# A change to a kernel

A Trainium2 kernel in Tile for eight cores. Each change is traced through the code before it is run; then its result is given, and at the end why.

## The inputs

From the reference program:

~~~python
kernel_name = 'mk_sandwich_d1_jaxref_r8_494994'
~~~

The reference program's inputs, by name, type and shape, before any split over the cores:

~~~text
L0_attn_x: bfloat16 [4, 1024, 128]
L0_attn_w_down_q: bfloat16 [64, 128]
L0_attn_w_down_kv: bfloat16 [64, 128]
L0_attn_w_up_q: bfloat16 [1024, 64]
L0_attn_w_up_k: bfloat16 [1024, 64]
L0_attn_w_up_v: bfloat16 [1024, 64]
L0_attn_w_out: bfloat16 [128, 1024]
L0_attn_ln_scale: bfloat16 [128]
L0_attn_ln_bias: bfloat16 [128]
L0_ffn_router_kernel_DE: bfloat16 [128, 8]
L0_ffn_kernel_gating_EDF: bfloat16 [8, 128, 256]
L0_ffn_kernel_up_EDF: bfloat16 [8, 128, 256]
L0_ffn_kernel_down_EFD: bfloat16 [8, 256, 128]
~~~

## The kernel

This version passes the check below.

~~~python
import numpy as np
from concourse import bass, mybir
dt = mybir.dt
F16, BF, F32 = dt.float16, dt.bfloat16, dt.float32
ACT = mybir.ActivationFunctionType
ALU = mybir.AluOpType
PSUM = bass.MemoryType.PSUM
EPS = 1e-5
NJ = 4
OWN_POS = [0, 1, 6, 7]
PAR_POS = [2, 3, 4, 5]
SEGS = [(256, 256), (0, 128), (128, 128), (512, 256), (768, 256)]
def input_shard_spec():
    return {"L0_attn_x": (("core_a", "core_b"), None, None)}
def _tables():
    inv = 1.0 / 10000.0 ** (np.arange(0, 64, 2, dtype=np.float32) / 64)
    fr = np.outer(np.arange(1024, dtype=np.float32), inv)
    cos = np.concatenate([np.cos(fr), np.cos(fr)], -1)[:, ::2].T
    sin = np.concatenate([np.sin(fr), np.sin(fr)], -1)[:, ::2].T
    C = np.concatenate([cos, cos, cos, cos], 0)
    S = np.concatenate([-sin, sin, -sin, sin], 0)
    tab = np.stack([C, S], 1)
    rope = np.zeros((2, 128, 2, 1024), np.float32)
    for half in range(2):
        for t in range(4):
            own = half * 512 + 4 * np.arange(128) + t
            par = (1 - half) * 512 + 4 * np.arange(128) + t
            rope[half, :, :, OWN_POS[t] * 128 : OWN_POS[t] * 128 + 128] = tab[:, :, own]
            rope[half, :, :, PAR_POS[t] * 128 : PAR_POS[t] * 128 + 128] = tab[:, :, par]
    perm = np.zeros((128, 256), np.float32)
    for h in range(2):
        for i in range(32):
            for two in range(2):
                row = h * 64 + 2 * i + two
                perm[row, h * 64 + two * 32 + i] = 1
                perm[row, 128 + h * 64 + (1 - two) * 32 + i] = 1
    cst = np.concatenate([np.eye(128, dtype=np.float32), perm], 1)
    return rope.astype(np.float16), cst.astype(np.float16)
def kernel(tc, ins, outs):
    nc = tc.nc
    pre = "L0_attn_"
    out = outs[0]
    rope_np, cst_np = _tables()
    rope_d = nc.inline_tensor(rope_np, name="rope_tab")
    cst_d = nc.inline_tensor(cst_np, name="cst_tab")
    x_d = ins[pre + "x"]
    import contextlib
    st = contextlib.ExitStack()
    with st:
        cp = st.enter_context(tc.tile_pool(name="const", bufs=1))
        wp = st.enter_context(tc.tile_pool(name="work", bufs=4))
        pS = st.enter_context(tc.tile_pool(name="pS", bufs=2, space=PSUM))
        pO = st.enter_context(tc.tile_pool(name="pO", bufs=1, space=PSUM))
        pM = st.enter_context(tc.tile_pool(name="pM", bufs=2, space=PSUM))
        pY = st.enter_context(tc.tile_pool(name="pY", bufs=1, space=PSUM))
        snd = [cp.tile([128, 2, 128], F16, name=f"snd{k}") for k in range(2)]
        rcv = [cp.tile([128, 8, 256], F16, name=f"rcv{k}") for k in range(2)]
        mine = cp.tile([128, 4, 128], BF, name="mine")
        PIECES = [(0, 1), (1, 1), (2, 2)]
        every = [cp.tile([128, 8, n * 128], BF, name=f"every{t}") for t, n in PIECES]
        cc = st.enter_context(
            tc.collective(
                replica_groups=[list(range(8))],
                shared_outs=[r[:] for r in rcv] + [e[:] for e in every],
                sems=5,
            )
        )
        st.enter_context(tc.manual_schedule())
        def mm(o, l, r, start=True, stop=True, **kw):
            return nc.tensor.matmul(o, l, r, start=start, stop=stop, **kw)
        def bank(tag="m", dtype=F32):
            if tag == "m":
                return pM.tile([128, 512 if dtype == F32 else 1024], dtype, name="bm", tag="m")
            return {"Y": Y, "pt": Y[:, 256:512].bitcast(F16), "ptb": Y[:, 256:512].bitcast(BF), "ao": Y[:, 128:256], "py": Y[:, 0:128]}[tag]
        Y = pY.tile([128, 512], F32, name="Y")
        held = set()
        def lock(name):
            while name in held:
                yield "hop"
            held.add(name)
        pid = nc.sync.partition_id()
        half = nc.sync.snap(pid & 1)
        ppid = nc.gpsimd.partition_id()
        ph = nc.gpsimd.snap(1 - (ppid & 1))
        pr = nc.s_assert_within(ppid >> 1, 0, 3)
        x_sb = cp.tile([128, 8, 128], BF, name="x_sb")
        cst = cp.tile([128, 384], F16, name="cst")
        rope = cp.tile([128, 2, 1024], F16, name="rope")
        xo = x_d[0, bass.ds(half * 512, 512), :].rearrange("(p t) d -> p t d", t=4)
        xp = x_d[0, bass.ds((1 - half) * 512, 512), :].rearrange("(p t) d -> p t d", t=4)
        nc.sync.dma_start(out=x_sb[:, 0:2, :], in_=xo[:, 0:2, :])
        nc.sync.dma_start(out=x_sb[:, 2:4, :], in_=xp[:, 0:2, :])
        epsh = cp.tile([128, 1], F32, name="epsh")
        nc.vector.memset(epsh[:], float(EPS * EPS / (1.0 + EPS)))
        dummy = cp.tile([128, 1], F32, name="dummy")
        nc.scalar.activation(dummy[:], epsh[:], ACT.Sqrt)
        wdn = cp.tile([128, 128], BF, name="wdn")
        nc.scalar.dma_start(out=cst[:], in_=cst_d[:, :])
        nc.scalar.dma_start(out=wdn[0:64, :], in_=ins[pre + "w_down_q"][:, :])
        nc.scalar.dma_start(out=wdn[64:128, :], in_=ins[pre + "w_down_kv"][:, :])
        sb2 = cp.tile([128, 2], BF, name="sb2")
        nc.scalar.dma_start(out=sb2[:, 0:1], in_=ins[pre + "ln_scale"][:].unsqueeze(1))
        nc.scalar.dma_start(out=sb2[:, 1:2], in_=ins[pre + "ln_bias"][:].unsqueeze(1))
        wqk = cp.tile([128, 4, 128], BF, name="wqk")
        phalf = nc.gpsimd.snap(ppid & 1)
        nc.gpsimd.dma_start(out=wqk[:, :, 0:64], in_=ins[pre + "w_up_q"][bass.ds(phalf * 512, 512), :].rearrange("(t p) c -> p t c", p=128))
        nc.gpsimd.dma_start(out=wqk[:, :, 64:128], in_=ins[pre + "w_up_k"][bass.ds(phalf * 512, 512), :].rearrange("(t p) c -> p t c", p=128))
        nc.sync.dma_start(out=x_sb[:, 4:6, :], in_=xp[:, 2:4, :])
        nc.sync.dma_start(out=x_sb[:, 6:8, :], in_=xo[:, 2:4, :])
        for a in range(2):
            nc.sync.dma_start(
                out=rope[:, :, 512 * a : 512 * a + 512],
                in_=rope_d[bass.ds(half, 1), :, :, 512 * a : 512 * a + 512].rearrange("o p a b -> p (o a) b"),
            )
        cka = cp.tile([128, 8, 65], F16, name="cka")
        ident = cst[:, 0:128]
        perm = cst[:, 128:384]
        identb = cp.tile([128, 128], BF, name="identb")
        nhalf = cp.tile([128, 4], F32, name="nhalf")
        wv = cp.tile([128, 4, 128], BF, name="wv")
        wT = [cp.tile([128, 4, 256], BF, name=f"wT{s}") for s in range(2)]
        kT = [cp.tile([128, 1024], F16, name=f"kT{j}") for j in range(NJ)]
        qT = [cp.tile([128, 4, 2, 256], F16, name=f"qT{j}") for j in range(NJ)]
        nc.vector.memset(wT[0][64:128], 0.0)
        nc.vector.memset(wT[1][0:64], 0.0)
        nc.gpsimd.memset(nhalf[:], -0.5)
        nc.gpsimd.memset(cka[:, :, 64:65], 1.0)
        for j in range(NJ):
            nc.gpsimd.memset(qT[j][64:128, :, 0, :], 0.0)
            nc.gpsimd.memset(qT[j][0:64, :, 1, :], 0.0)
        nc.gpsimd.memset(wv[:], 0.0)
        nc.gpsimd.tensor_copy(identb[:], ident)
        wdT = cp.tile([128, 128], F16, name="wdT")
        sbf = cp.tile([128, 2], F32, name="sbf")
        bet = cp.tile([128, 1], F32, name="bet")
        wdTu = cp.tile([128, 128], BF, name="wdTu")
        def down_weight():
            ps = bank("m")
            mm(ps[:, 0:128], wdn[:], ident)
            nc.scalar.copy(wdTu[:], ps[:, 0:128])
            nc.vector.tensor_copy(sbf[:], sb2[:])
            nc.vector.tensor_scalar(wdT[:], ps[:, 0:128], sbf[:, 0:1], float((1.0 + EPS) ** -0.5), ALU.mult, ALU.mult)
            mm(ps[:, 256:257], wdTu[:], sb2[:, 1:2])
            nc.vector.tensor_copy(bet[:], ps[:, 256:257])
        def up_weights(j2):
            ps = bank("m")
            for k in range(2):
                mm(ps[:, k * 256 : k * 256 + 256], wqk[:, 2 * j2 + k, :], perm)
            for s in range(2):
                r = slice(64 * s, 64 * s + 64)
                nc.scalar.copy(wT[s][r, 2 * j2 : 2 * j2 + 2, :].rearrange("p a b -> p (a b)"), ps[r, :])
        bsx = cp.tile([128, 8, 6], F32, name="bsx")
        mvx = cp.tile([128, 8, 2], F32, name="mvx")
        rh = cp.tile([128, 8], F32, name="rh")
        ry = cp.tile([128, 8], F32, name="ry")
        xn = cp.tile([128, 8, 128], F16, name="xn")
        xnT = cp.tile([128, 1024], F16, name="xnT")
        cT = cp.tile([128, 1024], F16, name="cT")
        def g_stats(g):
            for i in range(4 * g, 4 * g + 4):
                nc.vector.bn_stats(bsx[:, i, :], x_sb[:, i, :])
            for i in range(4 * g, 4 * g + 4):
                nc.vector.bn_aggr(mvx[:, i, :], bsx[:, i, :])
            s = slice(4 * g, 4 * g + 4)
            nc.scalar.activation(rh[:, s], mvx[:, s, 1], ACT.Sqrt, bias=epsh[:, 0:1])
            nc.vector.reciprocal(rh[:, s], rh[:, s])
        def g_norm(g):
            for i in range(4 * g, 4 * g + 4):
                nc.vector.tensor_scalar(xn[:, i, :], x_sb[:, i, :], mvx[:, i, 0:1], rh[:, i : i + 1], ALU.subtract, ALU.mult)
        def g_trans(g):
            pt = bank("pt")
            for i in range(4 * g, 4 * g + 4):
                nc.tensor.transpose(pt[:, (i % 4) * 128 : (i % 4) * 128 + 128], xn[:, i, :], ident)
            nc.scalar.copy(xnT[:, 512 * g : 512 * g + 512], pt)
        def g_lat(g):
            sl = slice(512 * g, 512 * g + 512)
            pc = bank("m")
            mm(pc[:], wdT[:], xnT[:, sl])
            nc.scalar.activation(cT[:, sl], pc[:], ACT.Identity, bias=bet[:, 0:1])
        def g_cka(g):
            pt = bank("pt")
            for i in range(4):
                c0 = 512 * g + i * 128
                nc.tensor.transpose(pt[:, i * 128 : i * 128 + 128], cT[:, c0 : c0 + 128], ident)
            nc.vector.tensor_copy(cka[:, 4 * g : 4 * g + 4, 0:64], pt[:, 0:512].rearrange("p (t c) -> p t c", t=4)[:, :, 64:128])
        ntag = [0]
        def unit(j, isk, u, eng=None, tags=("m", "m", "Y")):
            isk = int(isk)
            cs = slice(256 * u, 256 * u + 256)
            p = bank(tags[ntag[0] % len(tags)])
            ntag[0] += 1
            for s in range(2):
                mm(p[:, 256 * s : 256 * s + 256], wT[isk][:, j, 128 * s : 128 * s + 128], cT[:, cs])
            t = wp.tile([128, 2, 256], F16, name="rp", bufs=4)
            nc.vector.tensor_mul(t[:], p[:].rearrange("p (s c) -> p s c", s=2), rope[:, :, cs])
            e = eng or nc.gpsimd
            e2 = eng or nc.vector
            if isk:
                e.tensor_add(kT[j][:, cs], t[:, 0, :], t[:, 1, :])
            else:
                for h in range(2):
                    r = slice(64 * h, 64 * h + 64)
                    (e, e2)[h].tensor_add(qT[j][r, u, h, :], t[r, 0, :], t[r, 1, :])
        rl_all = cp.tile([128, 8, 8], F32, name="rl_all")
        blocks = []
        for si, (q0, C) in enumerate(SEGS):
            for j in range(NJ):
                nb = 4 if C == 256 else 2
                for b in range(nb):
                    blocks.append((si, q0, C, j, b, nb))
        Sb, Pb, Ob, Onb = {}, {}, {}, {}
        def QK(i):
            if i >= len(blocks):
                return
            si, q0, C, j, b, nb = blocks[i]
            S = Sb[i] = pS.tile([128, 1024], F32, name="S")
            nk = 512 // C
            u, o = q0 // 256, q0 % 256
            for kk in range(nk):
                kt = b * nk + kk
                mm(S[:, kk * 2 * C : kk * 2 * C + 2 * C], kT[j][:, kt * 128 : kt * 128 + 128], qT[j][:, u, :, o : o + C])
        def EXP(i):
            P = Pb[i] = wp.tile([128, 1024], BF, name="P")
            nc.scalar.activation(P[:], Sb.pop(i)[:], ACT.Exp, scale=0.125)
        def PV(i):
            si, q0, C, j, b, nb = blocks[i]
            nk, nq = 512 // C, C // 128
            P = Pb.pop(i)
            if b == 0:
                Ob[0] = pO.tile([128, 512], F32, name="O")
            Ov = Ob[0][:, 0 : 2 * nq * 66].rearrange("p (h t c) -> p h t c", h=2, t=nq)
            for kk in range(nk):
                kt = b * nk + kk
                for h in range(2):
                    for t in range(nq):
                        mm(
                            Ov[:, h, t, 0:65],
                            P[:, (2 * kk + h) * C + t * 128 : (2 * kk + h) * C + t * 128 + 128],
                            cka[:, kt, :],
                            start=(kt == 0 and h == 0 and t == 0),
                            stop=(kt == 7 and h == 1 and t == nq - 1),
                            skip_group_check=True,
                        )
            if b == nb - 1:
                if j == 0:
                    Onb[si] = wp.tile([128, nq, 512], F16, name="On", bufs=3)
                On = Onb[si]
                t0 = q0 // 128
                rl = rl_all[:, t0 : t0 + nq, 2 * j : 2 * j + 2].rearrange("p t h -> p h t")
                nc.vector.reciprocal(rl, Ov[:, :, :, 64])
                nc.vector.tensor_tensor(
                    On[:, :, j * 128 : j * 128 + 128].rearrange("p t (h c) -> p h t c", h=2),
                    Ov[:, :, :, 0:64],
                    rl.unsqueeze(3).to_broadcast([128, 2, nq, 64]),
                    ALU.mult,
                )
        wo = cp.tile([128, 512], BF, name="wo")
        M = cp.tile([128, 4, 128], F16, name="M")
        wr = cp.tile([128, 8], BF, name="wr")
        wg = cp.tile([128, 8, 256], BF, name="wg")
        wu = cp.tile([128, 8, 256], BF, name="wu")
        wdw = cp.tile([128, 8, 2, 128], BF, name="wdw")
        def late_loads():
            for t in (wo[0:1, 0:1], wr[0:1, 0:1], wg[0:1, 0, 0:1], wu[0:1, 0, 0:1], wdw[0:1, 0, 0, 0:1]):
                nc.vector.tensor_copy(t, cT[0:1, 1023:1024])
            nc.sync.dma_start(out=wo[:], in_=ins[pre + "w_out"][:, bass.ds(half * 512, 512)])
            wv_d = ins[pre + "w_up_v"][bass.ds(half * 512, 512), :].rearrange("(t h p) c -> h p t c", h=2, p=64)
            nc.sync.dma_start(out=wv[0:64, :, 0:64], in_=wv_d[0])
            nc.sync.dma_start(out=wv[64:128, :, 64:128], in_=wv_d[1])
            nc.sync.dma_start(out=wr[:], in_=ins["L0_ffn_router_kernel_DE"][:, :])
            nc.sync.dma_start(out=wg[:], in_=ins["L0_ffn_kernel_gating_EDF"][:, :, :].rearrange("e d f -> d e f"))
            nc.sync.dma_start(out=wu[:], in_=ins["L0_ffn_kernel_up_EDF"][:, :, :].rearrange("e d f -> d e f"))
            nc.sync.dma_start(out=wdw[:], in_=ins["L0_ffn_kernel_down_EFD"][:, :, :].rearrange("e (a p) d -> p e a d", p=128))
        y_sb = cp.tile([128, 4, 128], F32, name="y_sb")
        H = "hop"
        def build_M():
            for t in range(4):
                i = OWN_POS[t]
                nc.gpsimd.tensor_scalar(ry[:, t : t + 1], mvx[:, i, 1:2], EPS, None, ALU.add)
            nc.gpsimd.tensor_tensor(ry[:, 0:4], ry[:, 0:4], nhalf[:, 0:4], ALU.pow)
            woT = cp.tile([128, 4, 128], BF, name="woT")
            yield from lock("pt")
            for k in range(4):
                nc.tensor.transpose(bank("ptb")[:, k * 128 : k * 128 + 128], wo[:, k * 128 : k * 128 + 128], identb[:])
            yield H
            nc.vector.tensor_copy(woT[:].rearrange("p a b -> p (a b)"), bank("ptb"))
            held.discard("pt")
            yield H
            ps = bank("m")
            for k in range(4):
                mm(ps[:, k * 128 : k * 128 + 128], wv[:, k, :], woT[:, k, :])
            nc.vector.tensor_copy(M[:].rearrange("p a b -> p (a b)"), ps[:])
            for t in range(4):
                i = OWN_POS[t]
                nc.gpsimd.tensor_scalar(y_sb[:, t, :], x_sb[:, i, :], mvx[:, i, 0:1], ry[:, t : t + 1], ALU.subtract, ALU.mult)
        def out_proj(On, t):
            yield from lock("pt")
            pt = bank("pt")
            for j in range(NJ):
                nc.tensor.transpose(pt[:, j * 128 : j * 128 + 128], On[:, t, j * 128 : j * 128 + 128], ident)
            yield H
            OnT = wp.tile([128, 4, 128], F16, name="OnT")
            nc.vector.tensor_copy(OnT[:].rearrange("p a b -> p (a b)"), pt[:])
            held.discard("pt")
            yield H
            yield from lock("ao")
            ao_ps = bank("ao")
            for j in range(NJ):
                mm(ao_ps[:, 0:128], OnT[:, j, :], M[:, j, :], start=(j == 0), stop=(j == NJ - 1))
            yield H
        def send_partial(On, k):
            for t in range(2):
                yield from out_proj(On, t)
                nc.vector.tensor_copy(snd[k][:, t, :], bank("ao"))
                held.discard("ao")
                yield 200
            inc = cc.remote_dma_broadcast_einops(rcv[k][:], snd[k][:].rearrange("p t d -> p (t d)"), remote_sem=cc.sems[k], repeat="R p f -> S p R f")
            cc.wait_inc(cc.sems[k], inc, acquire=[rcv[k][:]])
        def add_partial(yr, t, n):
            r = rcv[t // 2][:].rearrange("p (a b) f -> p a b f", b=2)
            c = (t % 2) * 128
            rv = r[:, bass.ds(pr, 1), bass.ds(ph, 1), c : c + n * 128]
            y3 = y_sb[:, t : t + n, :].rearrange("p t d -> p (t d)")
            nc.gpsimd.tensor_add(yr[:].rearrange("p t d -> p (t d)").unsqueeze(1).unsqueeze(1), y3.unsqueeze(1).unsqueeze(1), rv)
        def publish(k):
            t, n = PIECES[k]
            sem = cc.sems[2 + k]
            inc = cc.remote_dma_broadcast_einops(every[k][:], mine[:, t : t + n, :].rearrange("p t d -> p (t d)"), remote_sem=sem, repeat="R p f -> S p R f")
            cc.wait_inc(sem, inc, acquire=[every[k][:]])
        def store(k):
            t, n = PIECES[k]
            ov = out[:, :, :].flatten_outer_dims().rearrange("(r p t) d -> p r t d", r=8, p=128)
            nc.sync.dma_start(out=ov[:, :, t : t + n, :], in_=every[k][:].rearrange("p r (t d) -> p r t d", t=n))
        def ln_rstd(src, res):
            bs = wp.tile([128, 6], F32, name="bs")
            mv = wp.tile([128, 2], F32, name="mv", bufs=8)
            r = wp.tile([128, 1], F32, name="r", bufs=8)
            nc.vector.bn_stats(bs[:], src)
            yield 200
            nc.vector.bn_aggr(mv[:], bs[:])
            yield 100
            nc.vector.tensor_scalar(r[:], mv[:, 1:2], EPS, None, ALU.add)
            nc.gpsimd.tensor_tensor(r[:], r[:], nhalf[:, 0:1], ALU.pow)
            res[:] = [mv[:, 0:1], r[:]]
            yield H
            yield H
        def tail(On, ti, t):
            yr = wp.tile([128, 1, 128], F32, name="yr")
            add_partial(yr, t, 1)
            yield from out_proj(On, ti)
            ao = wp.tile([128, 128], F32, name="ao")
            nc.vector.tensor_add(ao[:], bank("ao"), yr[:, 0, :])
            held.discard("ao")
            yield 200
            st_ = []
            yield from ln_rstd(ao[:], st_)
            x1 = wp.tile([128, 128], F32, name="x1")
            nc.vector.tensor_scalar(x1[:], ao[:], st_[0], st_[1], ALU.subtract, ALU.mult)
            yield 256
            nc.vector.tensor_add(x1[:], x1[:], x_sb[:, OWN_POS[t], :])
            yield 200
            yield from ln_rstd(x1[:], st_)
            th = wp.tile([128, 128], F16, name="th")
            nc.vector.tensor_scalar(th[:], x1[:], st_[0], st_[1], ALU.subtract, ALU.mult)
            yield H
            yield from lock("pt")
            pt = bank("pt")
            nc.tensor.transpose(pt[:, 0:128], th[:], ident)
            yield H
            tT = wp.tile([128, 128], F16, name="tT")
            nc.vector.tensor_copy(tT[:], pt[:, 0:128])
            held.discard("pt")
            yield H
            yield from lock("ao")
            mm(bank("ao")[:, 0:8], tT[:], wr[:])
            W = wp.tile([128, 8], F32, name="W")
            def router():
                yield H
                lg = wp.tile([128, 8], F32, name="lg")
                nc.vector.tensor_copy(lg[:], bank("ao")[:, 0:8])
                held.discard("ao")
                yield 70
                srt = wp.tile([128, 8], F32, name="srt")
                nc.vector.max(srt[:], lg[:])
                yield 70
                nm = wp.tile([128, 1], F32, name="nm")
                nc.vector.tensor_scalar(nm[:], srt[:, 0:1], -1.0, None, ALU.mult)
                yield H
                ex = wp.tile([128, 8], F32, name="ex")
                sm = wp.tile([128, 1], F32, name="sm")
                nc.scalar.activation(ex[:], srt[:], ACT.Exp, bias=nm[:, 0:1], accum_out=sm[:, 0:1])
                yield H
                d = wp.tile([128, 1], F32, name="d")
                nc.vector.reciprocal(sm[:], sm[:])
                yield 70
                nc.vector.scalar_tensor_tensor(d[:], ex[:, 1:2], -1.0, sm[:], ALU.add, ALU.mult)
                yield H
                tt = wp.tile([128, 1], F32, name="tt")
                nc.scalar.activation(tt[:], d[:], ACT.Tanh, scale=-0.5)
                yield H
                w2 = wp.tile([128, 2], F32, name="w2")
                W2 = wp.tile([128, 8], F32, name="W2")
                nc.vector.tensor_scalar(w2[:, 0:1], tt[:], -0.25, 0.25, ALU.mult, ALU.add)
                nc.vector.tensor_scalar(w2[:, 1:2], tt[:], 0.5, None, ALU.mult)
                yield 140
                nc.vector.tensor_scalar(W2[:], lg[:], srt[:, 1:2], w2[:, 0:1], ALU.is_ge, ALU.mult)
                nc.vector.tensor_scalar(W[:], lg[:], srt[:, 0:1], w2[:, 1:2], ALU.is_equal, ALU.mult)
                yield 140
                nc.vector.tensor_add(W[:], W[:], W2[:])
                yield H
                state["w"] = True
            state = {}
            bg.append(router())
            yield from lock("experts")
            acc = wp.tile([128, 128], F32, name="acc")
            pgu, tg, hh = {}, {}, {}
            for e in range(9):
                if e < 8:
                    p = pgu[e] = bank("m")
                    for f in range(2):
                        mm(p[:, f * 128 : f * 128 + 128], wg[:, e, f * 128 : f * 128 + 128], tT[:])
                    for f in range(2):
                        mm(p[:, 256 + f * 128 : 384 + f * 128], wu[:, e, f * 128 : f * 128 + 128], tT[:])
                    tg[e] = wp.tile([128, 256], F16, name="tg")
                    nc.scalar.activation(tg[e][:], p[:, 0:256], ACT.Tanh, scale=0.5)
                if e >= 1:
                    p, t_ = pgu.pop(e - 1), tg.pop(e - 1)
                    nc.vector.scalar_tensor_tensor(t_[:], t_[:], 1.0, p[:, 0:256], ALU.add, ALU.mult)
                    yield 330
                    hh[e - 1] = wp.tile([128, 256], F16, name="hh", bufs=9)
                    nc.vector.tensor_mul(hh[e - 1][:], t_[:], p[:, 256:512])
                    yield 330
                yield H
            while not state.get("w"):
                yield H
            pys = []
            acc1 = wp.tile([128, 128], F32, name="acc1")
            for a in range(3):
                if a < 2:
                    pys.append(bank("m"))
                    for n in range(4 * a, 4 * a + 4):
                        for f in range(2):
                            mm(pys[a][:, (n % 4) * 128 : (n % 4) * 128 + 128], hh[n][:, f * 128 : f * 128 + 128], wdw[:, n, f, :], start=(f == 0), stop=(f == 1))
                if a > 0:
                    for n in range(4 * a - 4, 4 * a):
                        py = pys[a - 1][:, (n % 4) * 128 : (n % 4) * 128 + 128]
                        ac = (acc, acc1)[n % 2]
                        if n < 2:
                            nc.vector.tensor_scalar(ac[:], py, W[:, n : n + 1], None, ALU.mult)
                        else:
                            nc.vector.scalar_tensor_tensor(ac[:], py, W[:, n : n + 1], ac[:], ALU.mult, ALU.add)
                        yield 263
                if a < 2:
                    yield H
            nc.vector.tensor_add(acc[:], acc[:], acc1[:])
            yield H
            held.discard("experts")
            yield from ln_rstd(acc[:], st_)
            nc.vector.tensor_scalar(acc[:], acc[:], st_[0], st_[1], ALU.subtract, ALU.mult)
            yield 256
            nc.vector.tensor_add(mine[:, t, :], acc[:], x1[:])
            publish(t)
        def last_tail(On):
            V = nc.vector
            yr = cp.tile([128, 2, 128], F32, name="yr2")
            add_partial(yr, 2, 2)
            nc.scalar.activation(dummy[:], epsh[:], ACT.Silu)
            OnT = []
            for t in range(2):
                pt = bank("m", F16)
                for j in range(NJ):
                    nc.tensor.transpose(pt[:, j * 128 : j * 128 + 128], On[:, t, j * 128 : j * 128 + 128], ident)
                o = wp.tile([128, 4, 128], F16, name="OnT")
                V.tensor_copy(o[:].rearrange("p a b -> p (a b)"), pt[:, 0:512])
                OnT.append(o)
            for t in range(2):
                for j in range(NJ):
                    mm(Y[:, t * 128 : t * 128 + 128], OnT[t][:, j, :], M[:, j, :], start=(j == 0), stop=(j == NJ - 1))
            ao = cp.tile([128, 2, 128], F32, name="ao2")
            V.tensor_add(ao[:].rearrange("p t d -> p (t d)"), Y[:, 0:256], yr[:].rearrange("p t d -> p (t d)"))
            def ln2(src, name):
                bs = cp.tile([128, 2, 6], F32, name=name + "b")
                mv = cp.tile([128, 2, 2], F32, name=name + "m")
                r = cp.tile([128, 2], F32, name=name + "r")
                for t in range(2):
                    V.bn_stats(bs[:, t, :], src[:, t, :])
                for t in range(2):
                    V.bn_aggr(mv[:, t, :], bs[:, t, :])
                V.tensor_scalar(r[:], mv[:, :, 1], EPS, None, ALU.add)
                nc.gpsimd.tensor_tensor(r[:], r[:], nhalf[:, 0:2], ALU.pow)
                return mv, r
            def norm2(dst, src, mr):
                mv, r = mr
                for t in range(2):
                    V.tensor_scalar(dst[:, t, :], src[:, t, :], mv[:, t, 0:1], r[:, t : t + 1], ALU.subtract, ALU.mult)
            x1 = cp.tile([128, 2, 128], F32, name="x12")
            norm2(x1, ao, ln2(ao, "l1"))
            V.tensor_add(x1[:], x1[:], x_sb[:, 6:8, :])
            th = cp.tile([128, 2, 128], F16, name="th2")
            norm2(th, x1, ln2(x1, "l2"))
            pt = bank("pt")
            for t in range(2):
                nc.tensor.transpose(pt[:, t * 128 : t * 128 + 128], th[:, t, :], ident)
            tT = cp.tile([128, 256], F16, name="tT2")
            V.tensor_copy(tT[:], pt[:, 0:256])
            pl = Y[:, 0:16]
            for t in range(2):
                mm(pl[:, 8 * t : 8 * t + 8], tT[:, t * 128 : t * 128 + 128], wr[:])
            sg, pu = {}, {}
            def gates(k):
                pg = pS.tile([128, 1024], F32, name="S")
                for e in (2 * k, 2 * k + 1):
                    for f in range(2):
                        c = (e % 2) * 512 + f * 256
                        mm(pg[:, c : c + 256], wg[:, e, f * 128 : f * 128 + 128], tT[:])
                sg[k] = wp.tile([128, 1024], F16, name="sg")
                nc.scalar.activation(sg[k][:], pg[:], ACT.Silu)
            def ups(e):
                p = pu[e] = bank("m")
                for f in range(2):
                    mm(p[:, f * 256 : f * 256 + 256], wu[:, e, f * 128 : f * 128 + 128], tT[:])
            lg = cp.tile([128, 2, 8], F32, name="lg2")
            srt = cp.tile([128, 2, 8], F32, name="srt2")
            ex = cp.tile([128, 2, 8], F32, name="ex2")
            dn = cp.tile([128, 2, 8], F32, name="dn2")
            sm = cp.tile([128, 2], F32, name="sm2")
            d = cp.tile([128, 2], F32, name="d2")
            tt = cp.tile([128, 2], F32, name="tt2")
            w2 = cp.tile([128, 2, 2], F32, name="w22")
            W = cp.tile([128, 2, 8], F32, name="W2")
            W2 = cp.tile([128, 2, 8], F32, name="W22")
            hh, py = {}, {}
            def mul(e):
                hh[e] = wp.tile([128, 512], F16, name="hh2", bufs=8)
                V.tensor_mul(hh[e][:], sg[e // 2][:, (e % 2) * 512 : (e % 2) * 512 + 512], pu[e][:])
            def down(e):
                if e % 2 == 0:
                    py["b"] = pO.tile([128, 512], F32, name="O") if e % 4 == 0 else Y
                p = py[e] = py["b"][:, (e % 2) * 256 : (e % 2) * 256 + 256]
                for t in range(2):
                    for f in range(2):
                        mm(p[:, t * 128 : t * 128 + 128], hh[e][:, f * 256 + t * 128 : f * 256 + t * 128 + 128], wdw[:, e, f, :], start=(f == 0), stop=(f == 1))
            acc = cp.tile([128, 2, 128], F32, name="acc2")
            def add(e):
                for t in range(2):
                    p = py[e][:, t * 128 : t * 128 + 128]
                    if e == 0:
                        V.tensor_scalar(acc[:, t, :], p, W[:, t, 0:1], None, ALU.mult)
                    else:
                        V.scalar_tensor_tensor(acc[:, t, :], p, W[:, t, e : e + 1], acc[:, t, :], ALU.mult, ALU.add)
            gates(0)
            V.tensor_copy(lg[:].rearrange("p t e -> p (t e)"), pl)
            for t in range(2):
                V.max(srt[:, t, :], lg[:, t, :])
            V.tensor_tensor(ex[:], srt[:], srt[:, :, 0:1].to_broadcast([128, 2, 8]), ALU.subtract)
            nc.scalar.activation(ex[:], ex[:], ACT.Tanh, scale=0.5)
            ups(0)
            ups(1)
            gates(1)
            mul(0)
            V.tensor_scalar(dn[:], ex[:], -1.0, 1.0, ALU.mult, ALU.add)
            ups(2)
            mul(1)
            V.reciprocal(dn[:], dn[:])
            ups(3)
            gates(2)
            mul(2)
            V.scalar_tensor_tensor(ex[:], ex[:], 1.0, dn[:], ALU.add, ALU.mult)
            ups(4)
            mul(3)
            V.reduce_sum(sm[:], ex[:], axis=mybir.AxisListType.X)
            ups(5)
            gates(3)
            V.reciprocal(sm[:], sm[:])
            down(0)
            V.scalar_tensor_tensor(d[:], ex[:, :, 1], -1.0, sm[:], ALU.add, ALU.mult)
            nc.scalar.activation(tt[:], d[:], ACT.Tanh, scale=-0.5)
            mul(4)
            down(1)
            ups(6)
            V.tensor_scalar(w2[:, :, 0], tt[:], -0.5, 0.5, ALU.mult, ALU.add)
            for t in range(2):
                V.tensor_scalar(W2[:, t, :], lg[:, t, :], srt[:, t, 1:2], w2[:, t, 0:1], ALU.is_ge, ALU.mult)
                V.tensor_scalar(W[:, t, :], lg[:, t, :], srt[:, t, 0:1], tt[:, t : t + 1], ALU.is_equal, ALU.mult)
            V.tensor_add(W[:], W[:], W2[:])
            mul(5)
            down(2)
            down(3)
            ups(7)
            add(0)
            mul(6)
            add(1)
            down(4)
            mul(7)
            down(5)
            add(2)
            add(3)
            down(6)
            add(4)
            down(7)
            add(5)
            add(6)
            add(7)
            norm2(acc, acc, ln2(acc, "l3"))
            V.tensor_add(mine[:, 2:4, :], acc[:], x1[:])
            publish(2)
        bg = []
        def run_bg(budget):
            live = list(bg)
            while live and budget > 0:
                for g in list(live):
                    try:
                        c = next(g)
                    except StopIteration:
                        bg.remove(g)
                        live.remove(g)
                        continue
                    if c == H:
                        live.remove(g)
                    else:
                        budget -= c
        g_stats(0)
        down_weight()
        g_norm(0)
        up_weights(0)
        g_trans(0)
        g_stats(1)
        g_norm(1)
        g_lat(0)
        unit(0, False, 1, nc.vector, tags=("m",))
        nc.scalar.activation(dummy[:], epsh[:], ACT.Exp)
        unit(0, True, 0, nc.vector, tags=("m",))
        g_trans(1)
        unit(0, True, 1, nc.vector, tags=("m",))
        QK(0)
        g_lat(1)
        g_cka(0)
        up_weights(1)
        unit(0, True, 2, nc.gpsimd, tags=("m",))
        unit(0, True, 3, nc.gpsimd, tags=("m",))
        late_loads()
        nblk = len(blocks)
        first_unit = {0: 1, 1: 0, 3: 2, 4: 3}
        LOOK = 5
        todo = []
        for i, (si, q0, C, j, b, nb) in enumerate(blocks):
            if b == 0 and si in first_unit and i > 0:
                todo.append((i, j, False, first_unit[si]))
            if si == 0 and i > 3:
                todo.append((i, j, True, b))
        for i in range(nblk + 1):
            if i < nblk:
                EXP(i)
                QK(i + 1)
            n = 0
            while todo and (todo[0][0] <= i + LOOK and n < 2 or i > 9 and n < 1):
                _, j, isk, u = todo.pop(0)
                unit(j, isk, u, tags=("m", "m", "Y") if i < 14 else ("m",))
                n += 1
            if i == 0:
                g_cka(1)
                continue
            if i == 16:
                bg.append(build_M())
            run_bg(1000)
            PV(i - 1)
            si, q0, C, j, b, nb = blocks[i - 1]
            if j == NJ - 1 and b == nb - 1:
                On = Onb[si]
                if si in (0, 3):
                    bg.append(send_partial(On, si // 3))
                elif si in (1, 2):
                    bg.append(tail(On, 0, si - 1))
        while bg:
            run_bg(100000)
        last_tail(Onb[4])
        for k in range(3):
            store(k)
~~~

## The check

Each version is built for the chip and then run in the instruction-level simulator with its race detector on. The run must end, and the outputs must be finite and agree with the reference within bounds. A version can fail by a data race, a semaphore race, a deadlock, NaN or inf, wrong values, a read of memory that it has not written, or a refusal by the build. The simulator fills memory that was never written with NaN and refuses most reads of bytes that still belong to an earlier tile. Tile gives a tile its slot at its first write; tiles of one tag take their slots in the order in which the code first writes them, while other ready work may be reordered; a deadlock over slots is found when the kernel is built.

## Change 1, to the kernel above

~~~diff
--- before.py
+++ after.py
@@ -191,7 +191,7 @@
             ntag[0] += 1
             for s in range(2):
                 mm(p[:, 256 * s : 256 * s + 256], wT[isk][:, j, 128 * s : 128 * s + 128], cT[:, cs])
-            t = wp.tile([128, 2, 256], F16, name="rp", bufs=4)
+            t = wp.tile([128, 2, 256], F16, name="rp", bufs=8)
             nc.vector.tensor_mul(t[:], p[:].rearrange("p (s c) -> p s c", s=2), rope[:, :, cs])
             e = eng or nc.gpsimd
             e2 = eng or nc.vector
@@ -274,22 +274,23 @@
         y_sb = cp.tile([128, 4, 128], F32, name="y_sb")
         H = "hop"
         def build_M():
+            woT = cp.tile([128, 4, 128], BF, name="woT")
+            yield from lock("pt")
+            for k in range(4):
+                nc.tensor.transpose(bank("ptb")[:, k * 128 : k * 128 + 128], wo[:, k * 128 : k * 128 + 128], identb[:])
+            yield H
+            nc.vector.tensor_copy(woT[:].rearrange("p a b -> p (a b)"), bank("ptb"))
+            held.discard("pt")
+            yield H
+            ps = bank("m")
+            for k in range(4):
+                mm(ps[:, k * 128 : k * 128 + 128], wv[:, k, :], woT[:, k, :])
+            nc.vector.tensor_copy(M[:].rearrange("p a b -> p (a b)"), ps[:])
+        def make_y():
             for t in range(4):
                 i = OWN_POS[t]
                 nc.gpsimd.tensor_scalar(ry[:, t : t + 1], mvx[:, i, 1:2], EPS, None, ALU.add)
             nc.gpsimd.tensor_tensor(ry[:, 0:4], ry[:, 0:4], nhalf[:, 0:4], ALU.pow)
-            woT = cp.tile([128, 4, 128], BF, name="woT")
-            yield from lock("pt")
-            for k in range(4):
-                nc.tensor.transpose(bank("ptb")[:, k * 128 : k * 128 + 128], wo[:, k * 128 : k * 128 + 128], identb[:])
-            yield H
-            nc.vector.tensor_copy(woT[:].rearrange("p a b -> p (a b)"), bank("ptb"))
-            held.discard("pt")
-            yield H
-            ps = bank("m")
-            for k in range(4):
-                mm(ps[:, k * 128 : k * 128 + 128], wv[:, k, :], woT[:, k, :])
-            nc.vector.tensor_copy(M[:].rearrange("p a b -> p (a b)"), ps[:])
             for t in range(4):
                 i = OWN_POS[t]
                 nc.gpsimd.tensor_scalar(y_sb[:, t, :], x_sb[:, i, :], mvx[:, i, 0:1], ry[:, t : t + 1], ALU.subtract, ALU.mult)
@@ -660,7 +661,9 @@
             if i == 0:
                 g_cka(1)
                 continue
-            if i == 16:
+            if i == 3:
+                make_y()
+            if i == 12:
                 bg.append(build_M())
             run_bg(1000)
             PV(i - 1)
~~~

### Trace

1. The hunks in order.
   - Hunk 1: `bufs=4` becomes `bufs=8` for tag `rp`, shape [128, 2, 256] F16, in SBUF.
   - Hunk 2: the `ry` and `y_sb` arithmetic leaves generator `build_M` for a plain function `make_y`. `build_M` keeps `woT`, the `ptb` transposes in `Y[:, 256:512]`, one `m` bank and `M`.
   - Hunk 3: `make_y()` runs at `i == 3`; `build_M()` is appended at `i == 12` instead of 16.

2. Hunk 1, space. One `rp` tile is 2·256·2 = 1024 bytes per partition, so growth is 4096 bytes. The const pool comes to about 89 KB: the largest parts are `qT` 16384, `kT` 8192, `rcv` 8192, the `every` tiles 8192, and `wg`, `wu`, `wdw` 12288. The work pool is about 64 KB with `rp` at 8192. About 153 KB stands against the roughly 208 KiB usable that the Trainium skill gives under "SBUF — State Buffer". That is tens of KiB short of the limit.

3. Hunk 1, order. Each `rp` tile is written by `nc.vector.tensor_mul(t[:], ...)` and read by adds inside the same `unit`. More slots only delay reuse, and no wait points at a later instruction. Closed.

4. `make_y` contains no `yield`, so calling it emits its instructions at once. Its reads at i = 3:
   - `mvx[:, i, ...]` for positions 0, 1, 6, 7, written by `g_stats(0)` and `g_stats(1)` before the loop.
   - `x_sb`, loaded by four DMAs at the top.
   - `nhalf[:, 0:4]`, from `nc.gpsimd.memset(nhalf[:], -0.5)`.

   `y_sb` is allocated just above, and `ry` has no other user.

5. `make_y`, engine legality. All operands are SBUF, so GpSimd's lack of PSUM access is not touched. The `pow` result feeds `ry[:, t : t + 1]` on the same partitions, so the stale-read warning about different Q7 cores does not apply: each core reads what it wrote. The first reader of `y_sb` is `add_partial`, in `tail`, appended at i = 24 or later. Closed.

6. Does `build_M` at i = 12 meet units still using `Y`? `unit` picks from `("m", "m", "Y")` while i < 14 and takes no lock, whereas `ptb` is half of `Y`. The old start, 16, lay beyond that window; the new one lies inside it. The transposes are emitted at i = 12 and `nc.vector.tensor_copy(woT...)` at i = 13, after that trip's units. A `Y` unit at i = 13 would overwrite the transposes, and tracking would order the accesses without saving the values.

7. The queue by hand. Blocks 0–15 are segment 0, 16–23 segment 1. `todo` starts with keys 4, 4, 5, 6, 7, 8, 8, 9, 10, 11, 12, 12, 13, 14, 15, then 16, 18, 20, 22. With `LOOK = 5`, the takes are:
   - i = 0: two; i = 1: two; i = 2: one (total 5).
   - i = 3: two; i = 4, 5, 6: one each (10).
   - i = 7: two; i = 8, 9, 10: one each (15).
   - i = 11: key 16 (item 16).
   - i = 12: key 18, through `i > 9 and n < 1` (item 17).
   - i = 13: key 20 (item 18).

8. Five calls precede the loop, so `ntag` is 5 at item 1, and item k uses index (4 + k) % 3. Index 2 is `Y`, giving k = 1, 4, 7, 10, 13, 16. Item 16 falls at i = 11. Item 17 has 21 % 3 = 0 and item 18 has 22 % 3 = 1, both `m`. From i = 14 the tuple is `("m",)`. Nothing writes `Y` between the transposes and the copy. The suspicion closes by one trip.

9. At i = 11, item 16's `tensor_mul` reads `Y`; the i = 12 transposes then write the same tile, so the write-after-read is tracked, bank included. `g_cka(1)` used `pt` at i = 0, long before.

10. At i = 14 `build_M` takes an `m` bank after that trip's unit; both slots are released by vector multiplies already emitted. `wo` and `wv` come from `late_loads`, emitted before the loop, so the PE can only wait on DMAs that precede it. No cycle forms.

11. `M` is finished at i = 14. `send_partial` is appended at i = 16 and reads `M` from i = 18 or later. The `pt` lock is released at i = 13, before `out_proj` asks for it at i = 17.

12. No fault was found. The riskiest new access is the `ptb` transpose and copy over trips 12 and 13; the line `ntag[0] += 1` with the five earlier calls puts the last `Y` unit at i = 11. The forecast is a pass.

Verdict before the run: it passes the check (chance of passing: 94 in 100).

### Result

The version passed the check.

## Why change 1 passed

A near version read memory that it had not written, or went out of bounds:

~~~text
concourse.bass_interp.WorkerFailure: Worker process crashed during simulation: 1 (exit code 1), 2 (exit code 1), 3 (exit code 1), 4 (exit code 1), 5 (exit code 1), 6 (exit code 1), 7 (exit code 1), 8 (exit code 1)
Worker 1 raised RuntimeError: Attempt to read data for sbuf tensor M_201 (id: 49) accessed memory that's uninitialized
(The other workers' errors are in this exception's `raised`, and on stderr.)
~~~

From that version to this one:

~~~diff
--- before.py
+++ after.py
@@ -664,5 +664,5 @@
             if i == 3:
                 make_y()
-            if i == 18:
+            if i == 12:
                 bg.append(build_M())
             run_bg(1000)
~~~

The easiest thing to break is the order between writing `M` and its first read. In `build_M` each `yield H` ends the turn, since `run_bg` does `live.remove(g)`. `build_M` therefore takes three trips: transposes, the `woT` copy, then `nc.vector.tensor_copy(M[:]...)`.

`send_partial` is appended after `PV(15)` at i = 16. It transposes at 17, copies `OnT` at 18 and issues `mm(ao_ps[:, 0:128], OnT[:, j, :], M[:, j, :], ...)` at 19.

`if i == 12:` puts the write of `M` at i = 14, five trips earlier. With `if i == 18:`, `build_M` joins `bg` behind `send_partial`, and its three turns are 18, 19 and 20. The matmul at 19 is emitted before any write of `M` exists, so no dependency can order it after one. That matches the near version's "sbuf tensor M_201" being uninitialized.

The deciding rule comes from the code and the message: a read must be emitted after the write that fills the tile.

The first kernel started at 16 and wrote `M` at 18, ahead of the read at 19. Starting at 12 also places the transposes in `Y` inside the window where units may use `Y`. There `ntag` keeps them apart: the last such unit is at i = 11.

On a chip. No chip run of this version is shown, and a pass in the simulator leaves that open.

The trace in hindsight. The forecast was right. Step 11 decided it: "`M` is finished at i = 14", with the reading matmul later. Its "from i = 18 or later" is a loose bound; the trip is 19. Recounting steps 7 and 8 gives item 16 on `Y` at i = 11, and items 17 and 18 on `m`. 

Step 12 named the `Y` transposes as the riskiest access, while the near version's run shows that lateness of `M` is what actually breaks. The passing result settles the `Y` reuse, the earlier `make_y` and the larger `rp` for this simulator run. No step rested on left-out lines.

To carry over. When a change moves the start of a background generator that fills a tile, count its turns to the write and the reader's turns to the first read, including their order in the list. A write emitted after its read cannot protect it.
